# A change to a kernel

A Trainium2 kernel in raw Bass. Each change is traced through the code before it is run; then its result is given, and at the end why.

## The inputs

The reference program's inputs, by name, type and shape:

~~~text
L0_attn_x: float32 [4, 512, 128]
L0_attn_Wq: float32 [128, 128]
L0_attn_bq: float32 [128]
L0_attn_Wk: float32 [128, 128]
L0_attn_bk: float32 [128]
L0_attn_Wv: float32 [128, 128]
L0_attn_bv: float32 [128]
L0_ffn_W_enc: float32 [128, 256]
L0_ffn_b_enc: float32 [256]
L0_ffn_W_s2c: float32 [256, 64]
L0_ffn_b_s2c: float32 [64]
L0_ffn_Wr: float32 [64, 8]
L0_ffn_br: float32 [8]
L0_ffn_W1: float32 [8, 64, 128]
L0_ffn_b1: float32 [8, 128]
L0_ffn_W2: float32 [8, 128, 64]
L0_ffn_b2: float32 [8, 64]
L0_ffn_W_c2s: float32 [64, 256]
L0_ffn_b_c2s: float32 [256]
L0_ffn_W_dec: float32 [256, 128]
L0_ffn_b_dec: float32 [128]
L0_ffn_ln_g: float32 [128]
L0_ffn_ln_b: float32 [128]
~~~

## The kernel

This version passes the check below. Parts that the changes do not touch are left out, as marked.

~~~python
from contextlib import ExitStack
import concourse.bass as bass
from concourse import mybir
ALU = mybir.AluOpType
ACT = mybir.ActivationFunctionType
AX_X = mybir.AxisListType.X
F32 = mybir.dt.float32
BF16 = mybir.dt.bfloat16
U32 = mybir.dt.uint32
P = 128
EPS = 1e-5
WARM_UP = 6
def attention_moe_block(
    nc: bass.Bass,
    x, Wq, bq, Wk, bk, Wv, bv,
    W_enc, b_enc, W_s2c, b_s2c, Wr, br, W1, b1, W2, b2,
    W_c2s, b_c2s, W_dec, b_dec, ln_g, ln_b,
    out,
):
    B, S, D = x.shape
    H = W_enc.shape[1]
    M = W_s2c.shape[1]
    E = Wr.shape[1]
    EH = W1.shape[2]
    T = S // P
    TH = T // 2
    SH = S // 2
    HC = H // P
    assert D == P and EH == P and M == 64 and E == 8 and T * D == 512 and HC == 2
    SCALE = float(D) ** -0.5
    R_ENC, R_C2S, R_B1 = 0, HC, 2 * HC
    R_S2C = R_B1 + E
    ROWS = R_S2C + 1
    x_dram = x.rearrange("b (p t) d -> b p t d", t=T)
    out_dram = out.rearrange("b (p t) d -> b p t d", t=T)
    gates_dram = [nc.dram_tensor(f"gates{b}", [E, S], F32) for b in range(B)]
    with ExitStack() as ctx:
        def sb(name, shape, dt=F32):
            return ctx.enter_context(nc.sbuf_tensor(name, shape, dt))
        def psum(name, shape):
            return ctx.enter_context(nc.psum_tensor(name, shape, F32))
        def sem(name):
            return ctx.enter_context(nc.semaphore(name))
# ... lines 44 to 68 left out
        br_all = sb("br_all", [P, E])
# ... lines 70 to 116 left out
        logits = sb("logits", [P, 2, T, E])
# ... lines 118 to 138 left out
        LN_X, LN_ATT, LN_MID, LN_DEC, LN_Z = range(5)
        HALVES = [(0, TH), (TH, T)]
        def parts(n, b):
            if n in (LN_ATT, LN_MID):
                return HALVES
            if n == LN_X:
                return HALVES if b < 2 else [(0, T)]
            return HALVES if b == B - 1 else [(0, T)]
        def parts_done(n, b, i):
            return sum(len(parts(n, k)) for k in range(b)) + i + 1
# ... lines 149 to 158 left out
        ps_t = psum("ps_t", [P, S])
        ps_o = psum("ps_o", [P, 2, S])
        ps_ac = psum("ps_ac", [P, 3, S])
        ps_a = ps_ac[:, 0]
        ps_c = ps_ac[:, 1:3]
        def xnT_halves(b):
            return [(ps_a, 0, S)] if b else [(ps_a, 0, SH), (ps_t, SH, S)]
        def y_halves(b):
            return [(ps_a, 0, S)] if b else [(ps_o[:, 0], 0, SH), (ps_o[:, 1], SH, S)]
        def cont_bank(b):
            return ps_a if b else ps_t
        def hT_bank(b):
            return ps_o[:, 0] if b == B - 1 else ps_a
        def attn_out(t):
            return ps_o[:, t // TH, t % TH * P:(t % TH + 1) * P]
        def enc_bank(b, c):
            return (ps_c if b in (0, 2) else ps_o)[:, c]
        def logit_banks(b):
            return ps_c if b in (0, 2) else ps_o
        HIDDEN_BANKS = [(ps_s, ps_c, ps_s, ps_c), (ps_s, ps_c, ps_o, ps_s), (ps_o, ps_s, ps_c, ps_o)]
        FETCHES = [(0, 1), (1, 2), (2, 4), (4, 6), (6, 8)]
        FETCH_OF = [j for j, (e0, e1) in enumerate(FETCHES) for _ in range(e0, e1)]
        def hidden_banks(b, e):
            banks = HIDDEN_BANKS[min(max(b - 1, 0), 2)][e // 2]
            return banks[:, :, e % 2 * SH:(e % 2 + 1) * SH]
        def spikes2_bank(b, h, c):
            return (ps_s if b == B - 1 and c else ps_c)[:, h, c * SH:(c + 1) * SH]
        def token_halves(ap):
            return ap.rearrange("p (h s) -> p h s", h=2)
        def decoded_bank(b, t):
            if b == B - 1:
                return ps_o[:, 0] if t >= TH else ps_t
            return ps_a
        def decoded(b, t):
            return decoded_bank(b, t)[:, t * P:(t + 1) * P]
        def c2s_done(b, c):
            return b + 1 + (c if b == B - 1 else 0)
        def scaled_bank(h):
            return ps_o[:, 1] if h else ps_a
# ... lines 198 to 244 left out
        pe_moe = sem("pe_moe")
# ... lines 246 to 254 left out
        a_exp = sem("a_exp")
        a_pT = sem("a_pT")
# ... lines 257 to 259 left out
        a_cont = sem("a_cont")
        a_e2 = sem("a_e2")
        a_moe = sem("a_moe")
        a_c2s = sem("a_c2s")
# ... lines 264 to 283 left out
        v_logit = sem("v_logit")
# ... lines 285 to 298 left out
        def _(sp):
            def row(vec, n=1):
                return vec.rearrange("(a d) -> a d", a=n)
# ... lines 302 to 328 left out
            def store(b, i):
                t0, t1 = parts(LN_Z, b)[i]
                if b < 2:
                    sp.wait_ge(g_out, b + 1)
                else:
                    sp.wait_ge(v_out, T * (b - 2) + t1)
                sp.dma_start(out_dram[b, :, t0:t1], x_out[:, b, t0:t1]).then_inc(d_out, 16)
            for b in range(B):
                sp.wait_ge(v_gate_blocks, b + 1)
                sp.dma_start(gates_dram[b].ap().rearrange("e (t j r) -> j (e t) r", t=T, r=32),
                             gate_blocks[:, b % 2]).then_inc(d_gate_out[b], 16)
                sp.wait_ge(d_gate_out[b], 16)
                if b >= 2:
                    sp.wait_ge(v_gated, E * (b - 1))
                    sp.wait_ge(pe_moe, b - 1)
                else:
                    sp.wait_ge(g_zero_rows, 4)
                sp.dma_start(gateT[0:E, b % 2], gates_dram[b].ap()).then_inc(d_gateT[b % 2], 16)
                for j, (e0, e1) in enumerate(FETCHES):
                    sp.dma_start(gate_all[:, b % 2, e0:e1],
                                 gates_dram[b].ap()[e0:e1].partition_broadcast(P)).then_inc(d_gate_in[b % 2][j], 16)
# ... lines 350 to 368 left out
            def inverse_std(n, b, i):
                t0, t1 = parts(n, b)[i]
                part = (slice(None), n, b % 2, slice(t0, t1))
                pool.wait_ge(v_veps[n], parts_done(n, b, i) + (n == LN_Z and b == B - 1 and i == 1))
                nc.gpsimd.tensor_tensor(rstd[part], var_eps[part], minus_half[:, t0:t1], ALU.pow).then_inc(g_rstd[n], 1)
            def minus_means(b):
                pool.wait_ge(g_rstd[LN_Z], b + 1)
                pool.wait_ge(v_mean, b + 1)
                nc.gpsimd.tensor_tensor(mean_rstd[:, b % 2], minus_mean[:, b % 2], rstd[:, LN_Z, b % 2],
                                        ALU.mult).then_inc(g_mean, 1)
            def z_add(b):
                pool.wait_ge(a_zn, T * (b + 1))
                nc.gpsimd.tensor_tensor(x_out[:, b], zn[:, b % 2], x_mid[:, b], ALU.add).then_inc(g_out, 1)
# ... lines 382 to 444 left out
        def _(act):
            def w_out():
                act.wait_ge(pe_wqk, 1)
                act.wait_ge(d_qk_bias, 32)
                for i in range(2):
                    nc.scalar.activation(w_qkT[:, i], ps_c[:, 0, i * D:(i + 1) * D], ACT.Identity,
                                         bias=b_qk[:, i:i + 1], scale=float(P)).then_inc(a_wqk, 1)
            def w_a_out():
                act.wait_ge(pe_wa, 1)
                nc.scalar.activation(w_a[:, :], ps_c[:, 1, 0:D], ACT.Identity, scale=SCALE / P ** 2).then_inc(a_wa, 1)
# ... lines 455 to 463 left out
            def y_out(b):
                for i, (bank, s0, s1) in enumerate(y_halves(b)):
                    act.wait_ge(pe_y, b + i + (b > 0) + 1)
                    nc.scalar.activation(yT[:, b % 2, s0:s1], bank[:, s0:s1], ACT.Identity).then_inc(a_y, 1)
            def values_out(b):
                act.wait_ge(pe_v, b + 1)
                nc.scalar.activation(v[:, b % 2], (ps_a[:, :] if b else ps_o[:, 1]).rearrange("p (t d) -> p t d", t=T),
                                     ACT.Identity).then_inc(a_v, 1)
            def exps(b, t):
                act.wait_ge(v_max, T * b + t + 1)
                nc.scalar.activation(probs[:, b % 2, t], ps_s[:, t % 2], ACT.Exp, bias=neg_max[:, b % 2, t:t + 1],
                                     accum_out=prob_sum[:, b % 2, t:t + 1]).then_inc(a_exp, 1)
            def pT_out(b, t):
                act.wait_ge(pe_pT, T * b + t + 1)
                nc.scalar.activation(probsT[:, b % 2, t], ps_t[:, :].rearrange("p (k q) -> p k q", k=T),
                                     ACT.Identity).then_inc(a_pT, 1)
            def attn_squares(b, h):
                act.wait_ge(pe_o, 2 * b + h + 1)
                for t in range(TH * h, TH * (h + 1)):
                    nc.scalar.activation(squares[:, b % 2, t], attn_out(t), ACT.Square,
                                         accum_out=square_sum[:, b % 2, t:t + 1]).then_inc(a_square, 1)
            def hT_out(b):
                act.wait_ge(pe_hT, b + 1)
                nc.scalar.activation(hT[:, b % 2], hT_bank(b)[:, :], ACT.Identity).then_inc(a_hT, 1)
            def spike(b, c):
                act.wait_ge(pe_enc, HC * b + c + 1)
                nc.scalar.activation(spikes[:, b % 2, c], enc_bank(b, c), ACT.Tanh,
                                     bias=bias_half[:, c:c + 1], scale=0.5).then_inc(a_enc, 1)
            def cont_out(b):
                act.wait_ge(pe_cont, b + 1)
                if b == 0:
                    act.wait_ge(v_bcont, 1)
                nc.scalar.activation(cont[:, b % 2], cont_bank(b)[:, 0:SH], ACT.Identity, bias=b_cont[:, :]).then_inc(a_cont, 1)
            def second_exp(b):
                act.wait_ge(v_diff, b + 1)
                nc.scalar.activation(e2[:, b % 2], top_diff[:, b % 2], ACT.Exp).then_inc(a_e2, 1)
            def moe_out(b):
                act.wait_ge(pe_moe, b + 1)
                nc.scalar.activation(moeT[:, b % 2], ps_t[:, 0:SH], ACT.Identity).then_inc(a_moe, 1)
            def spike2(b, c):
                act.wait_ge(pe_c2s, c2s_done(b, c))
                nc.scalar.activation(spikes2[:, b % 2, c].rearrange("p (h s) -> p h s", h=2),
                                     ps_c[:, :, c * SH:(c + 1) * SH], ACT.Tanh,
                                     bias=bias_half[:, HC + c:HC + c + 1], scale=0.5).then_inc(a_c2s, 1)
            def spike2_last(h, c):
                b = B - 1
                act.wait_ge(pe_c2s, c2s_done(b, c))
                nc.scalar.activation(spikes2[:, b % 2, c, h * SH:(h + 1) * SH], spikes2_bank(b, h, c),
                                     ACT.Tanh, bias=bias_half[:, HC + c:HC + c + 1], scale=0.5).then_inc(a_c2s, 1)
            def dec_square(b, i):
                if b in (0, B - 1):
                    act.wait_ge(pe_dec, parts_done(LN_DEC, b, i))
                else:
                    act.wait_ge(v_z1, parts_done(LN_DEC, b, i))
                for t in range(*parts(LN_DEC, b)[i]):
                    nc.scalar.activation(dec_squares[:, b % 2, t], decoded(b, t), ACT.Square,
                                         accum_out=dec_square_sum[:, b % 2, t:t + 1]).then_inc(a_dec_square, 1)
            def z_norm(b):
                act.wait_ge(g_mean, b + 1)
                act.wait_ge(g_rstd[LN_Z], b + 1)
                for t in range(T):
                    nc.scalar.activation(zn[:, b % 2, t], z[:, b % 2, t], ACT.Identity, bias=mean_rstd[:, b % 2, t:t + 1],
                                         scale=rstd[:, LN_Z, b % 2, t:t + 1]).then_inc(a_zn, 1)
            def z_square():
                act.wait_ge(v_z, T * (B - 1) + TH)
                for t in range(TH + 1):
                    if t == TH:
                        act.wait_ge(v_z, T * (B - 1) + TH + 1)
                    nc.scalar.activation(z_squares[:, t], z[:, (B - 1) % 2, t], ACT.Square,
                                         accum_out=z_square_sum[:, t:t + 1]).then_inc(a_z_square, 1)
# ... lines 534 to 555 left out
            values_out(1)
            exps(1, 0)
            pT_out(0, 3)
            exps(1, 1)
            pT_out(1, 0)
            attn_squares(0, 1)
            exps(1, 2)
            pT_out(1, 1)
            exps(1, 3)
            pT_out(1, 2)
            attn_squares(1, 0)
            act.wait_ge(v_bias2, 2)
            hT_out(0)
            pT_out(1, 3)
# ... lines 570 to 594 left out
            cont_out(1)
            exps(3, 1)
            moe_out(0)
            hT_out(2)
            second_exp(1)
            pT_out(3, 0)
            spike2(0, 0)
            spike2(0, 1)
            exps(3, 2)
            pT_out(3, 1)
            exps(3, 3)
            pT_out(3, 2)
            attn_squares(3, 0)
            spike(2, 0)
            pT_out(3, 3)
            spike(2, 1)
            attn_squares(3, 1)
            cont_out(2)
            second_exp(2)
            dec_square(0, 0)
            moe_out(1)
            hT_out(3)
            spike2(1, 0)
            spike2(1, 1)
            spike(3, 0)
            spike(3, 1)
            cont_out(3)
            second_exp(3)
            z_norm(0)
            dec_square(1, 0)
            moe_out(2)
            for c in range(HC):
# ... lines 627 to 637 left out
        def _(pe):
            def fold_qk():
                pe.wait_ge(g_centre, 2)
                pe.wait_ge(d_qk, 32)
                for i in range(2):
                    mm = nc.tensor.matmul(ps_c[:, 0, i * D:(i + 1) * D], w_qkv[:, i], centre[:, :],
                                          start=True, stop=True)
                mm.then_inc(pe_wqk, 1)
            def fold_v():
                pe.wait_ge(d_wv, 32)
                nc.tensor.matmul(ps_s[:, 1, 0:D], centre[:, :], w_qkv[:, 2], start=True, stop=False)
            def fold_bv():
                nc.tensor.matmul(ps_s[:, 1, 0:D], inv_row[:, :], bv_row[:, :], start=False, stop=True).then_inc(pe_wv, 1)
            def fold_a():
                pe.wait_ge(a_wqk, 2)
                nc.tensor.matmul(ps_c[:, 1, 0:D], w_qkT[:, 0], w_qkT[:, 1], start=True, stop=True).then_inc(pe_wa, 1)
            def warm_up(count):
                for _ in range(count):
                    nc.tensor.matmul(ps_t[:, :], zeros[:, 0:P], zeros[:, :], start=True, stop=True)
# ... lines 657 to 670 left out
            def project_y(b):
                if b == 0:
                    pe.wait_ge(a_wa, 1)
                for i, (bank, s0, s1) in enumerate(y_halves(b)):
                    pe.wait_ge(a_xnT, b + i + (b > 0) + 1)
                    nc.tensor.matmul(bank[:, s0:s1], w_a[:, :], xnT[:, b % 2, s0:s1],
                                     start=True, stop=True).then_inc(pe_y, 1)
            def project_v(b):
                if b == 0:
                    pe.wait_ge(v_wv, 3)
                    pe.wait_ge(a_y, 2)
                else:
                    pe.wait_ge(a_y, b + 2)
                for t in range(T):
                    mm = nc.tensor.matmul((ps_a if b else ps_o[:, 1])[:, t * P:(t + 1) * P],
                                          xnT[:, b % 2, t * P:(t + 1) * P], wv[:, :], start=True, stop=True)
                mm.then_inc(pe_v, 1)
            def scores(b, t):
                if b == 0 and t == 0:
                    pe.wait_ge(a_xnT, 2)
                if b == 0:
                    pe.wait_ge(a_y, t // TH + 1)
                elif t == 0:
                    pe.wait_ge(a_y, b + 2)
                if b == 0 and t == 1:
                    pe.wait_ge(v_wv, 3)
                if b == B - 1 and t < 2:
                    pe.wait_ge(v_gated, 6)
                elif T * b + t >= 2:
                    pe.wait_ge(a_exp, T * b + t - 1)
                nc.tensor.matmul(ps_s[:, t % 2], yT[:, b % 2, t * P:(t + 1) * P], xnT[:, b % 2],
                                 start=True, stop=True).then_inc(pe_s, 1)
            def turn_probs(b, t):
                pe.wait_ge(a_exp, T * b + t + 1)
                if T * b + t >= 1:
                    pe.wait_ge(a_pT, T * b + t)
                if t == 0 and b == 2:
                    pe.wait_ge(a_cont, 1)
                if t == 0 and b == B - 1:
                    pe.wait_ge(a_moe, 1)
                for k in range(T):
                    mm = nc.tensor.transpose(ps_t[:, k * P:(k + 1) * P], probs[:, b % 2, t, k * P:(k + 1) * P],
                                             ident[:, :])
                mm.then_inc(pe_pT, 1)
            def attend(b, t):
                pe.wait_ge(a_pT, T * b + t + 1)
                if t == 0:
                    pe.wait_ge(a_v, b + 1)
                if b >= 1 and t % TH == 0:
                    pe.wait_ge(v_mid, T * (b - 1) + t + TH)
                if b == B - 1 and t == 0:
                    pe.wait_ge(v_logit, B - 2)
                for k in range(T):
                    mm = nc.tensor.matmul(attn_out(t), probsT[:, b % 2, t, k], v[:, b % 2, k],
                                          start=(k == 0), stop=(k == T - 1))
                if t % TH == TH - 1:
                    mm.then_inc(pe_o, 1)
            def turn_h(b):
                pe.wait_ge(v_hn, T * (b + 1))
                if b < 2:
                    pe.wait_ge(a_v, b + 2)
                elif b == 2:
                    pe.wait_ge(a_cont, b)
                for t in range(T):
                    mm = nc.tensor.transpose(hT_bank(b)[:, t * P:(t + 1) * P], hn[:, b % 2, t], ident[:, :])
                mm.then_inc(pe_hT, 1)
            def encode(b, c):
                pe.wait_ge(a_hT, b + 1)
                if c == 0:
                    if b == 0:
                        pe.wait_ge(d_enc, 16)
                        pe.wait_ge(v_bias, 1)
                        pe.wait_ge(v_b2, 1)
                    elif b == 1:
                        pe.wait_ge(v_mid, T * (b + 2))
                    elif b == 2:
                        pe.wait_ge(a_c2s, HC)
                nc.tensor.matmul(enc_bank(b, c), w_enc[:, c * P:(c + 1) * P], hT[:, b % 2],
                                 start=True, stop=True).then_inc(pe_enc, 1)
            def to_cont(b):
                if b == 0:
                    pe.wait_ge(a_pT, 2 * T)
                elif b == 1:
                    pe.wait_ge(a_v, B)
                elif b == 2:
                    pe.wait_ge(a_hT, B - 1)
                else:
                    pe.wait_ge(v_z1, 1)
                    pe.wait_ge(a_dec_square, T)
                for c in range(HC):
                    pe.wait_ge(a_enc, HC * b + c + 1)
                    for h in range(2):
                        mm = nc.tensor.matmul(cont_bank(b)[h * M:(h + 1) * M, 0:SH], w_s2c[:, c],
                                              spikes[:, b % 2, c, h * SH:(h + 1) * SH],
                                              start=(c == 0), stop=(c == HC - 1))
                mm.then_inc(pe_cont, 1)
            def route(b):
                pe.wait_ge(a_cont, b + 1)
                if b == 0:
                    pe.wait_ge(d_router, 48)
                for u in range(TH):
                    for h in range(2):
                        half = slice(h * M, (h + 1) * M)
                        mm = nc.tensor.matmul(logit_banks(b)[:, h, u * E:(u + 1) * E],
                                              cont[half, b % 2, u * P:(u + 1) * P], w_r[half, :], start=True, stop=True)
                mm.then_inc(pe_logit, 1)
            def hidden_pair(b, p):
                if b == 0 and p == 0:
                    pe.wait_ge(d_w1, 32)
                if b < 2:
                    if p == 1:
                        pe.wait_ge(v_bdec, 1)
                        pe.wait_ge(v_logit, 2 * b + 1)
                        pe.wait_ge(a_c2s, HC * b)
                    if p >= 2:
                        pe.wait_ge(v_gated, E * b + 2 * (p - 1))
                elif b == 2:
                    if p == 0:
                        pe.wait_ge(v_gated, E + 6)
                    elif p == 1:
                        pe.wait_ge(a_c2s, HC * b)
                    elif p == 2:
                        pe.wait_ge(v_logit, B)
                    else:
                        pe.wait_ge(v_gated, E * b + 2)
                elif p == 2:
                    pe.wait_ge(a_c2s, HC * b)
                else:
                    pe.wait_ge(v_gated, {0: E * 2 + 6, 1: E * 3, 3: E * 3 + 2}[p])
                for e in range(2 * p, 2 * p + 2):
                    for h in range(2):
                        half = slice(h * M, (h + 1) * M)
                        mm = nc.tensor.matmul(hidden_banks(b, e)[:, h], w1[half, e], cont[half, b % 2],
                                              start=True, stop=True)
                mm.then_inc(pe_h, 1)
            def expert_biases(b):
                pe.wait_ge(d_gateT[b % 2], 16 * (b // 2 + 1))
                if b == 0:
                    pe.wait_ge(v_b2, 1)
                    pe.wait_ge(d_w2, 32)
                if b + 2 < B:
                    pe.wait_ge(a_pT, T * (b + 3))
                else:
                    pe.wait_ge(a_moe, b)
                for h in range(2):
                    nc.tensor.matmul(ps_t[h * M:(h + 1) * M, 0:SH], b2_plus[:, :], gateT[:, b % 2, h * SH:(h + 1) * SH],
                                     start=True, stop=False)
            def expert_out(b, e):
                pe.wait_ge(v_gated, E * b + e + 1)
                for h in range(2):
                    mm = nc.tensor.matmul(ps_t[h * M:(h + 1) * M, 0:SH], w2[:, e], gated[:, e, h * SH:(h + 1) * SH],
                                          start=False, stop=(e == E - 1))
                if e == E - 1:
                    mm.then_inc(pe_moe, 1)
            def to_spikes(b):
                pe.wait_ge(a_moe, b + 1)
                if b == 0:
                    pe.wait_ge(d_c2s, 32)
                for c in range(HC):
                    for h in range(2):
                        half = slice(h * M, (h + 1) * M)
                        mm = nc.tensor.matmul(spikes2_bank(b, h, c), w_c2s[half, c * P:(c + 1) * P],
                                              moeT[half, b % 2], start=True, stop=True)
                    if b == B - 1 or c == HC - 1:
                        mm.then_inc(pe_c2s, 1)
            def decode_bias(b, t0, t1):
                nc.tensor.matmul(decoded_bank(b, t0)[:, t0 * P:t1 * P].rearrange("p (t d) -> p t d", d=D),
                                 ones_bf[:, :], b_dec_stack[:, :].unsqueeze(1).to_broadcast([P, t1 - t0, D]),
                                 start=True, stop=False)
            def decode_part(b, i):
                t0, t1 = parts(LN_DEC, b)[i]
                if b == 2:
                    pe.wait_ge(v_z1, parts_done(LN_DEC, 1, 0))
                    pe.wait_ge(a_dec_square, T * b)
                if b < B - 1 or i == 0:
                    decode_bias(b, t0, t1)
                for c in range(HC):
                    pe.wait_ge(a_c2s, HC * b + HC * i + c + 1)
                    for t in range(t0, t1):
                        mm = nc.tensor.matmul(decoded(b, t), spikes2[:, b % 2, c, t * P:(t + 1) * P], w_dec[:, c],
                                              start=False, stop=(c == HC - 1 and t == t1 - 1))
                mm.then_inc(pe_dec, 1)
            def scaled_bias(h):
                t0, t1 = HALVES[h]
                if h == 0:
                    pe.wait_ge(g_bz, 7)
                    pe.wait_ge(a_dec_square, T * (B - 1))
                nc.tensor.matmul(scaled_bank(h)[:, t0 * P:t1 * P].rearrange("p (t d) -> p t d", d=D), ones_bf[:, :],
                                 b_z_stack[:, :].unsqueeze(1).to_broadcast([P, t1 - t0, D]), start=True, stop=False)
# ... lines 860 to 867 left out
                mm.then_inc(pe_scaled, 1)
            def decode(b, t):
                if b == 0 and t == 0:
                    pe.wait_ge(v_bdec, 7)
                if t == 0:
                    pe.wait_ge(a_c2s, HC * (b + 1))
                if t == 0:
                    pe.wait_ge(a_cont, b + 3)
                last = any(t == t1 - 1 for _, t1 in parts(LN_DEC, b))
                for t0, t1 in parts(LN_DEC, b):
                    if t == t0:
                        decode_bias(b, t0, t1)
                for c in range(HC):
                    mm = nc.tensor.matmul(decoded(b, t), spikes2[:, b % 2, c, t * P:(t + 1) * P], w_dec[:, c],
                                          start=False, stop=(last and c == HC - 1))
                if last:
                    mm.then_inc(pe_dec, 1)
# ... lines 885 to 896 left out
            pe.wait_ge(d_rows, 16 * 5)
            nc.tensor.transpose(ps_c[:, 0, 0:ROWS], bias_rows[:, :], ident[0:ROWS, 0:ROWS]).then_inc(pe_bias, 1)
            turn_probs(0, 0)
            scores(0, 2)
# ... lines 901 to 940 left out
            to_cont(0)
            scores(2, 0)
            route(0)
            scores(2, 1)
            project_v(2)
            pe.wait_ge(v_wdec, 8)
            pe.wait_ge(v_logit, 1)
            for c in range(HC):
                mm = nc.tensor.matmul(ps_c[:, 0, 0:D], ones[:, :], w_dec[:, c], start=(c == 0), stop=(c == HC - 1))
            mm.then_inc(pe_bdec, 1)
            turn_probs(2, 0)
            scores(2, 2)
            attend(2, 0)
# ... lines 954 to 974 left out
            scores(3, 1)
            to_cont(1)
            for e in range(4, E):
                expert_out(0, e)
            route(1)
            turn_h(2)
            to_spikes(0)
            turn_probs(3, 0)
            scores(3, 2)
            attend(3, 0)
            turn_probs(3, 1)
            scores(3, 3)
            attend(3, 1)
            turn_probs(3, 2)
            encode(2, 0)
            attend(3, 2)
            turn_probs(3, 3)
            encode(2, 1)
            attend(3, 3)
            hidden_pair(1, 0)
            to_cont(2)
            expert_biases(1)
            expert_out(1, 0)
            route(2)
            expert_out(1, 1)
            hidden_pair(1, 1)
            decode(0, 0)
            decode(0, 1)
            hidden_pair(1, 2)
            expert_out(1, 2)
            expert_out(1, 3)
            decode(0, 2)
            decode(0, 3)
            hidden_pair(1, 3)
            expert_out(1, 4)
            expert_out(1, 5)
            hidden_pair(2, 0)
            expert_out(1, 6)
            expert_out(1, 7)
            turn_h(3)
            to_spikes(1)
            expert_biases(2)
            encode(3, 0)
            encode(3, 1)
            expert_out(2, 0)
            expert_out(2, 1)
            to_cont(3)
            hidden_pair(2, 1)
            route(3)
            decode(1, 0)
            decode(1, 1)
            expert_out(2, 2)
            hidden_pair(2, 2)
            decode(1, 2)
            decode(1, 3)
            hidden_pair(2, 3)
            expert_out(2, 3)
            expert_out(2, 4)
            expert_out(2, 5)
            hidden_pair(3, 0)
            expert_out(2, 6)
            expert_out(2, 7)
            hidden_pair(3, 1)
            to_spikes(2)
            expert_biases(3)
            decode_part(2, 0)
            hidden_pair(3, 2)
            expert_out(3, 0)
            expert_out(3, 1)
            hidden_pair(3, 3)
            for e in range(2, E):
                expert_out(3, e)
            decode_bias(3, TH, T)
            for h in range(2):
                scaled_bias(h)
# ... lines 1050 to 1055 left out
        def _(dve):
# ... lines 1057 to 1067 left out
            def normed(n, b, i, source, result, done):
                t0, t1 = parts(n, b)[i]
                dve.wait_ge(g_rstd[n], parts_done(n, b, i))
                for t in range(t0, t1):
                    nc.vector.tensor_scalar(result(t), source(t), mean_var[:, n, b % 2, t, 0:1], inv(n, b, t),
                                            ALU.subtract, ALU.mult).then_inc(done, 1)
            def inv(n, b, t):
                return rstd[:, n, b % 2, t:t + 1]
            def x_stats(b, i=0):
                dve.wait_ge(d_x[b][0 if b else i], 16)
                statistics(LN_X, b, i, lambda t: x_in[:, b, t])
            def x_norm(b):
                for i in range(len(parts(LN_X, b))):
                    normed(LN_X, b, i, lambda t: x_in[:, b, t], lambda t: xn[:, b % 2, t], v_xn)
            def row_max(b, t):
                dve.wait_ge(pe_s, T * b + t + 1)
                nc.vector.tensor_reduce(neg_max[:, b % 2, t:t + 1], ps_s[:, t % 2], AX_X, ALU.max,
                                        negate=True).then_inc(v_max, 1)
            def attn_var(b, h):
                dve.wait_ge(a_exp, T * b + TH * (h + 1))
                part = slice(TH * h, TH * (h + 1))
                nc.vector.scalar_tensor_tensor(eps_term[:, b % 2, part], prob_sum[:, b % 2, part], EPS,
                                               prob_sum[:, b % 2, part], ALU.mult, ALU.mult).then_inc(v_epst, 1)
                dve.wait_ge(v_epst, 2 * b + h + 1)
                dve.wait_ge(a_square, T * b + TH * (h + 1))
                nc.vector.scalar_tensor_tensor(var_eps[:, LN_ATT, b % 2, part], square_sum[:, b % 2, part], 1.0 / D,
                                               eps_term[:, b % 2, part], ALU.mult,
                                               ALU.add).then_inc(v_veps[LN_ATT], 1)
            def mid_stats(b, h):
                dve.wait_ge(g_rstd[LN_ATT], parts_done(LN_ATT, b, h))
                for t in range(TH * h, TH * (h + 1)):
                    nc.vector.scalar_tensor_tensor(x_mid[:, b, t], attn_out(t), inv(LN_ATT, b, t), x_in[:, b, t],
                                                   ALU.mult, ALU.add).then_inc(v_mid, 1)
                dve.wait_ge(v_mid, T * b + TH * (h + 1))
                statistics(LN_MID, b, h, lambda t: x_mid[:, b, t])
            def mid_norm(b, h):
                normed(LN_MID, b, h, lambda t: x_mid[:, b, t], lambda t: hn[:, b % 2, t], v_hn)
            def router_top(b):
                i = b % 2
                dve.wait_ge(pe_logit, b + 1)
                if b == 0:
                    dve.wait_ge(d_router, 48)
                nc.vector.tensor_tensor(logits[:, i].rearrange("p (r u) e -> p r u e", r=2),
                                        logit_banks(b)[:, :, 0:2 * E].rearrange("p r (u e) -> p r u e", u=2),
                                        br_all[:, :].unsqueeze(1).unsqueeze(1).to_broadcast([P, 2, 2, E]),
                                        ALU.add).then_inc(v_logit, 1)
                dve.wait_ge(v_logit, b + 1)
                for t in range(T):
                    nc.vector.max(top[:, i, t], logits[:, i, t]).then_inc(v_top, 1)
                dve.wait_ge(v_top, T * (b + 1))
                nc.vector.tensor_tensor(top_diff[:, i], top[:, i, :, 1], top[:, i, :, 0],
                                        ALU.subtract).then_inc(v_diff, 1)
            def router_index(b):
                i = b % 2
                for t in range(T):
                    nc.vector.max_index(top_no[:, i, t], top[:, i, t], logits[:, i, t]).then_inc(v_topno, 1)
            def router_weights(b):
                i = b % 2
# ... lines 1126 to 1133 left out
                dve.wait_ge(a_e2, b + 1)
                nc.vector.tensor_scalar(e_sum[:, i], e2[:, i], 1.0, None, ALU.add).then_inc(v_gate, 1)
                dve.wait_ge(v_gate, count + 3)
                nc.vector.reciprocal(w_first[:, i], e_sum[:, i]).then_inc(v_gate, 1)
                dve.wait_ge(v_gate, count + 4)
                nc.vector.tensor_tensor(w_second[:, i], e2[:, i], w_first[:, i], ALU.mult).then_inc(v_gate, 1)
            def router_blocks(b):
                i = b % 2
                count = 9 * b
                def wide(w):
                    return w[:, i].unsqueeze(2).to_broadcast([P, T, E])
# ... lines 1145 to 1148 left out
                nc.vector.tensor_tensor(gate[:, i].rearrange("p e t -> p t e"), pick1[:, i], pick2[:, i],
                                        ALU.add).then_inc(v_gate, 2)
                dve.wait_ge(v_gate, count + 9)
                if b >= 2:
                    dve.wait_ge(d_gate_out[b - 2], 16)
                nc.vector.transpose(gate_blocks[:, i], gate[:, i].rearrange("p e t -> p (e t)")).then_inc(v_gate_blocks, 1)
            def router_gates(b):
                router_weights(b)
                router_blocks(b)
            def gate_hidden(b, e):
                dve.wait_ge(pe_h, E // 2 * b + e // 2 + 1)
                dve.wait_ge(d_gate_in[b % 2][FETCH_OF[e]], 16 * (b // 2 + 1))
                if e == 0 and b >= 1:
                    dve.wait_ge(pe_moe, b)
                nc.vector.scalar_tensor_tensor(token_halves(gated[:, e]), hidden_banks(b, e), b1_minus[:, e:e + 1],
                                               token_halves(gate_all[:, b % 2, e]),
                                               ALU.max, ALU.mult).then_inc(v_gated, 1)
            def dec_scale(b, i):
                t0, t1 = parts(LN_DEC, b)[i]
                dve.wait_ge(pe_dec, parts_done(LN_DEC, b, i))
                if b == 0:
                    dve.wait_ge(a_dec_square, T)
                    dve.wait_ge(d_ln, 32)
                nc.vector.tensor_tensor(z1[:, b % 2, t0:t1],
                                        decoded_bank(b, t0)[:, t0 * P:t1 * P].rearrange("p (t d) -> p t d", d=D),
                                        g_all[:, :].unsqueeze(1).to_broadcast([P, t1 - t0, D]),
                                        ALU.mult).then_inc(v_z1, 1)
            def dec_var(b, i):
                t0, t1 = parts(LN_DEC, b)[i]
                dve.wait_ge(a_dec_square, T * b + t1)
                nc.vector.tensor_scalar(var_eps[:, LN_DEC, b % 2, t0:t1], dec_square_sum[:, b % 2, t0:t1], 1.0 / D, EPS,
                                        ALU.mult, ALU.add).then_inc(v_veps[LN_DEC], 1)
            def z_scale(b, i):
                t0, t1 = parts(LN_Z, b)[i]
                decoded_part = [end for _, end in parts(LN_DEC, b)].index(t1)
                dve.wait_ge(g_rstd[LN_DEC], parts_done(LN_DEC, b, decoded_part))
                dve.wait_ge(v_z1, parts_done(LN_DEC, b, decoded_part))
                for t in range(t0, t1):
                    nc.vector.scalar_tensor_tensor(z[:, b % 2, t], z1[:, b % 2, t], inv(LN_DEC, b, t), b_all[:, :],
                                                   ALU.mult, ALU.add).then_inc(v_z, 1)
            def z_stats(b, i):
                dve.wait_ge(v_z, T * b + parts(LN_Z, b)[i][1])
                statistics(LN_Z, b, i, lambda t: z[:, b % 2, t])
            def scaled_weights():
                dve.wait_ge(g_scaled, 2)
                sources = [w_scaled[:, c] for c in range(HC)] + [b_scaled[:, :], b_all[:, :]]
                results = [w_z[:, c] for c in range(HC)] + [b_z[:, :], b_centred[:, :]]
                for k, source in enumerate(sources):
                    nc.vector.bn_stats(scaled_stats[:, k], source).then_inc(v_scaled, 1)
                dve.wait_ge(v_scaled, HC + 2)
                for k in range(HC + 2):
                    nc.vector.bn_aggr(scaled_mean[:, k], scaled_stats[:, k]).then_inc(v_scaled, 1)
                dve.wait_ge(v_scaled, 2 * (HC + 2))
                for k, (source, result) in enumerate(zip(sources, results)):
                    nc.vector.tensor_scalar(result, source, scaled_mean[:, k, 0:1], None, ALU.subtract).then_inc(v_scaled, 1)
            def z_last(h):
                b = B - 1
                dve.wait_ge(g_rstd[LN_DEC], parts_done(LN_DEC, b, h))
                dve.wait_ge(pe_scaled, h + 1)
                dve.wait_ge(v_scaled, 3 * (HC + 2))
                for t in range(*HALVES[h]):
                    nc.vector.scalar_tensor_tensor(z[:, b % 2, t], scaled_bank(h)[:, t * P:(t + 1) * P], inv(LN_DEC, b, t),
                                                   b_centred[:, :], ALU.mult, ALU.add).then_inc(v_z, 1)
            def z_last_var(t0, t1):
                dve.wait_ge(a_z_square, t1)
                nc.vector.tensor_scalar(var_eps[:, LN_Z, (B - 1) % 2, t0:t1], z_square_sum[:, t0:t1], 1.0 / D, EPS,
                                        ALU.mult, ALU.add).then_inc(v_veps[LN_Z], 1)
# ... lines 1216 to 1225 left out
            def z_means(b, i):
                t0, t1 = parts(LN_Z, b)[i]
                nc.vector.tensor_scalar(minus_mean[:, b % 2, t0:t1], mean_var[:, LN_Z, b % 2, t0:t1, 0], -1.0, None,
                                        ALU.mult).then_inc(v_mean, 1)
            def z_centre(b):
                for t in range(T):
                    nc.vector.tensor_scalar(zn[:, b % 2, t], z[:, b % 2, t], mean_var[:, LN_Z, b % 2, t, 0:1], None,
                                            ALU.subtract).then_inc(v_zn, 1)
            def z_add(b, i):
                dve.wait_ge(g_rstd[LN_Z], parts_done(LN_Z, b, i))
                for t in range(*parts(LN_Z, b)[i]):
                    if b < B - 1:
                        dve.wait_ge(v_zn, t + 1)
                    nc.vector.scalar_tensor_tensor(x_out[:, b, t], (zn if b < B - 1 else z)[:, b % 2, t], inv(LN_Z, b, t),
                                                   x_mid[:, b, t], ALU.mult, ALU.add).then_inc(v_out, 1)
# ... lines 1241 to 1342 left out
            router_index(1)
            router_gates(1)
            row_max(3, 2)
            row_max(3, 3)
            scaled_weights()
            attn_var(3, 0)
            mid_stats(3, 0)
            gate_hidden(1, 0)
            attn_var(3, 1)
            gate_hidden(1, 1)
            router_top(2)
            router_index(2)
            gate_hidden(1, 2)
            gate_hidden(1, 3)
            router_gates(2)
            gate_hidden(1, 4)
            gate_hidden(1, 5)
            mid_stats(3, 1)
            gate_hidden(1, 6)
            gate_hidden(1, 7)
            mid_norm(3, 0)
            mid_norm(3, 1)
            dec_var(0, 0)
            gate_hidden(2, 0)
            gate_hidden(2, 1)
            dec_scale(0, 0)
            z_scale(0, 0)
            z_stats(0, 0)
# ... lines 1371 to 1375 left out
            for e in range(3, 6):
                gate_hidden(2, e)
            dec_scale(1, 0)
            gate_hidden(2, 6)
            gate_hidden(2, 7)
            dec_var(1, 0)
            gate_hidden(3, 0)
            gate_hidden(3, 1)
            z_scale(1, 0)
            z_stats(1, 0)
            z_means(1, 0)
            for e in range(2, E):
                gate_hidden(3, e)
                if e == 3:
                    dec_scale(2, 0)
                if e == 5:
                    dec_var(2, 0)
            z_scale(2, 0)
            z_stats(2, 0)
            z_centre(2)
            z_add(2, 0)
# ... lines 1397 to 1405 left out
_INS = ["L0_attn_x", "L0_attn_Wq", "L0_attn_bq", "L0_attn_Wk", "L0_attn_bk", "L0_attn_Wv", "L0_attn_bv",
# ... lines 1407 to 1409 left out
def kernel(**inputs):
# ... lines 1411 to 1416 left out
    for name in _INS:
        a = _np.ascontiguousarray(inputs[name])
        arrays[f"in_{name}"] = a
        args.append(nc.dram_tensor(f"in_{name}", a.shape, _mybir.dt.from_np(a.dtype), kind="ExternalInput").ap())
    shape = tuple(inputs["L0_attn_x"].shape)
    args.append(nc.dram_tensor("out", shape, _mybir.dt.float32, kind="ExternalOutput").ap())
# ... lines 1423 to 1426 left out
~~~

## The check

Each version is built for the chip and then run in the instruction-level simulator with its race detector on. The run must end, and the outputs must be finite and agree with the reference within bounds. A version can fail by a data race, a semaphore race, a deadlock, NaN or inf, wrong values, a read of memory that it has not written, or a refusal by the build. The simulator fills memory that was never written with NaN and refuses most reads of bytes that still belong to an earlier tile. The race detector takes semaphore waits and drains, with what follows from them, as order. Queue order serves between TensorE's matmuls and transposes, except in the row-tile case below; on another engine it does not order a compute instruction's write after an earlier compute instruction's read, whatever the distance. It also counts as data races, when nothing orders them, two engines on one PSUM bank and 32-partition quadrant, reads included; two matmuls from different row tiles of one tiling mode into one bank and quadrant; and two Pool instructions in which different Q7 cores both read or both write the same 16 partitions, the cores being counted from each operand's start partition. A wait on an engine's compute instruction covers its earlier compute instructions. Most reads of SBUF or PSUM bytes last written under another tensor's name are refused, padding included.

## Change 1, to the kernel above

~~~diff
--- before.py
+++ after.py
@@ -173,8 +173,10 @@
             return ps_o[:, t // TH, t % TH * P:(t % TH + 1) * P]
         def enc_bank(b, c):
             return (ps_c if b in (0, 2) else ps_o)[:, c]
-        def logit_banks(b):
-            return ps_c if b in (0, 2) else ps_o
+        def logit_bank(b, h):
+            if b == 2:
+                return ps_a if h else ps_t
+            return (ps_o if b % 2 else ps_c)[:, h]
         HIDDEN_BANKS = [(ps_s, ps_c, ps_s, ps_c), (ps_s, ps_c, ps_o, ps_s), (ps_o, ps_s, ps_c, ps_o)]
         FETCHES = [(0, 1), (1, 2), (2, 4), (4, 6), (6, 8)]
         FETCH_OF = [j for j, (e0, e1) in enumerate(FETCHES) for _ in range(e0, e1)]
@@ -340,7 +342,7 @@
                 sp.wait_ge(d_gate_out[b], 16)
                 if b >= 2:
                     sp.wait_ge(v_gated, E * (b - 1))
-                    sp.wait_ge(pe_moe, b - 1)
+                    sp.wait_ge(pe_moe, E * (b - 1))
                 else:
                     sp.wait_ge(g_zero_rows, 4)
                 sp.dma_start(gateT[0:E, b % 2], gates_dram[b].ap()).then_inc(d_gateT[b % 2], 16)
@@ -498,7 +500,7 @@
                 act.wait_ge(v_diff, b + 1)
                 nc.scalar.activation(e2[:, b % 2], top_diff[:, b % 2], ACT.Exp).then_inc(a_e2, 1)
             def moe_out(b):
-                act.wait_ge(pe_moe, b + 1)
+                act.wait_ge(pe_moe, E * (b + 1))
                 nc.scalar.activation(moeT[:, b % 2], ps_t[:, 0:SH], ACT.Identity).then_inc(a_moe, 1)
             def spike2(b, c):
                 act.wait_ge(pe_c2s, c2s_done(b, c))
@@ -559,8 +561,8 @@
             exps(1, 1)
             pT_out(1, 0)
             attn_squares(0, 1)
+            pT_out(1, 1)
             exps(1, 2)
-            pT_out(1, 1)
             exps(1, 3)
             pT_out(1, 2)
             attn_squares(1, 0)
@@ -598,26 +600,26 @@
             hT_out(2)
             second_exp(1)
             pT_out(3, 0)
-            spike2(0, 0)
-            spike2(0, 1)
+            spike(2, 0)
             exps(3, 2)
             pT_out(3, 1)
             exps(3, 3)
+            spike(2, 1)
             pT_out(3, 2)
             attn_squares(3, 0)
-            spike(2, 0)
             pT_out(3, 3)
-            spike(2, 1)
+            cont_out(2)
             attn_squares(3, 1)
-            cont_out(2)
+            spike2(0, 0)
             second_exp(2)
+            spike2(0, 1)
             dec_square(0, 0)
+            hT_out(3)
             moe_out(1)
-            hT_out(3)
+            spike(3, 0)
+            spike(3, 1)
             spike2(1, 0)
             spike2(1, 1)
-            spike(3, 0)
-            spike(3, 1)
             cont_out(3)
             second_exp(3)
             z_norm(0)
@@ -719,7 +721,7 @@
                 if b >= 1 and t % TH == 0:
                     pe.wait_ge(v_mid, T * (b - 1) + t + TH)
                 if b == B - 1 and t == 0:
-                    pe.wait_ge(v_logit, B - 2)
+                    pe.wait_ge(v_logit, 2 * (B - 2))
                 for k in range(T):
                     mm = nc.tensor.matmul(attn_out(t), probsT[:, b % 2, t, k], v[:, b % 2, k],
                                           start=(k == 0), stop=(k == T - 1))
@@ -743,8 +745,6 @@
                         pe.wait_ge(v_b2, 1)
                     elif b == 1:
                         pe.wait_ge(v_mid, T * (b + 2))
-                    elif b == 2:
-                        pe.wait_ge(a_c2s, HC)
                 nc.tensor.matmul(enc_bank(b, c), w_enc[:, c * P:(c + 1) * P], hT[:, b % 2],
                                  start=True, stop=True).then_inc(pe_enc, 1)
             def to_cont(b):
@@ -768,19 +768,23 @@
                 pe.wait_ge(a_cont, b + 1)
                 if b == 0:
                     pe.wait_ge(d_router, 48)
+                elif b == 2:
+                    pe.wait_ge(a_pT, T * B)
                 for u in range(TH):
                     for h in range(2):
                         half = slice(h * M, (h + 1) * M)
-                        mm = nc.tensor.matmul(logit_banks(b)[:, h, u * E:(u + 1) * E],
+                        mm = nc.tensor.matmul(logit_bank(b, h)[:, u * E:(u + 1) * E],
                                               cont[half, b % 2, u * P:(u + 1) * P], w_r[half, :], start=True, stop=True)
                 mm.then_inc(pe_logit, 1)
             def hidden_pair(b, p):
                 if b == 0 and p == 0:
                     pe.wait_ge(d_w1, 32)
-                if b < 2:
+                if b == 1 and p == 0:
+                    pe.wait_ge(a_exp, T * B)
+                elif b < 2:
                     if p == 1:
                         pe.wait_ge(v_bdec, 1)
-                        pe.wait_ge(v_logit, 2 * b + 1)
+                        pe.wait_ge(v_logit, 2 * (b + 1))
                         pe.wait_ge(a_c2s, HC * b)
                     if p >= 2:
                         pe.wait_ge(v_gated, E * b + 2 * (p - 1))
@@ -790,7 +794,7 @@
                     elif p == 1:
                         pe.wait_ge(a_c2s, HC * b)
                     elif p == 2:
-                        pe.wait_ge(v_logit, B)
+                        pe.wait_ge(v_logit, 2 * B)
                     else:
                         pe.wait_ge(v_gated, E * b + 2)
                 elif p == 2:
@@ -808,8 +812,10 @@
                 if b == 0:
                     pe.wait_ge(v_b2, 1)
                     pe.wait_ge(d_w2, 32)
-                if b + 2 < B:
+                if b == 0:
                     pe.wait_ge(a_pT, T * (b + 3))
+                elif b == 1:
+                    pe.wait_ge(v_logit, 2 * B - 1)
                 else:
                     pe.wait_ge(a_moe, b)
                 for h in range(2):
@@ -820,8 +826,7 @@
                 for h in range(2):
                     mm = nc.tensor.matmul(ps_t[h * M:(h + 1) * M, 0:SH], w2[:, e], gated[:, e, h * SH:(h + 1) * SH],
                                           start=False, stop=(e == E - 1))
-                if e == E - 1:
-                    mm.then_inc(pe_moe, 1)
+                mm.then_inc(pe_moe, 1)
             def to_spikes(b):
                 pe.wait_ge(a_moe, b + 1)
                 if b == 0:
@@ -871,8 +876,10 @@
                     pe.wait_ge(v_bdec, 7)
                 if t == 0:
                     pe.wait_ge(a_c2s, HC * (b + 1))
-                if t == 0:
-                    pe.wait_ge(a_cont, b + 3)
+                if b == 0 and t == 0:
+                    pe.wait_ge(v_logit, 2 * (B - 1))
+                elif t == 0:
+                    pe.wait_ge(a_cont, B)
                 last = any(t == t1 - 1 for _, t1 in parts(LN_DEC, b))
                 for t0, t1 in parts(LN_DEC, b):
                     if t == t0:
@@ -944,7 +951,7 @@
             scores(2, 1)
             project_v(2)
             pe.wait_ge(v_wdec, 8)
-            pe.wait_ge(v_logit, 1)
+            pe.wait_ge(v_logit, 2)
             for c in range(HC):
                 mm = nc.tensor.matmul(ps_c[:, 0, 0:D], ones[:, :], w_dec[:, c], start=(c == 0), stop=(c == HC - 1))
             mm.then_inc(pe_bdec, 1)
@@ -978,69 +985,59 @@
                 expert_out(0, e)
             route(1)
             turn_h(2)
-            to_spikes(0)
             turn_probs(3, 0)
             scores(3, 2)
+            encode(2, 0)
             attend(3, 0)
             turn_probs(3, 1)
             scores(3, 3)
+            encode(2, 1)
             attend(3, 1)
             turn_probs(3, 2)
-            encode(2, 0)
+            hidden_pair(1, 0)
             attend(3, 2)
             turn_probs(3, 3)
-            encode(2, 1)
+            to_cont(2)
             attend(3, 3)
-            hidden_pair(1, 0)
-            to_cont(2)
+            route(2)
+            to_spikes(0)
             expert_biases(1)
             expert_out(1, 0)
-            route(2)
             expert_out(1, 1)
             hidden_pair(1, 1)
-            decode(0, 0)
-            decode(0, 1)
             hidden_pair(1, 2)
-            expert_out(1, 2)
-            expert_out(1, 3)
-            decode(0, 2)
-            decode(0, 3)
+            for t in range(T):
+                decode(0, t)
+            for e in range(2, 6):
+                expert_out(1, e)
             hidden_pair(1, 3)
-            expert_out(1, 4)
-            expert_out(1, 5)
             hidden_pair(2, 0)
+            turn_h(3)
             expert_out(1, 6)
             expert_out(1, 7)
-            turn_h(3)
+            encode(3, 0)
+            encode(3, 1)
             to_spikes(1)
             expert_biases(2)
-            encode(3, 0)
-            encode(3, 1)
             expert_out(2, 0)
             expert_out(2, 1)
             to_cont(3)
             hidden_pair(2, 1)
             route(3)
-            decode(1, 0)
-            decode(1, 1)
-            expert_out(2, 2)
+            for t in range(T):
+                decode(1, t)
             hidden_pair(2, 2)
-            decode(1, 2)
-            decode(1, 3)
             hidden_pair(2, 3)
-            expert_out(2, 3)
-            expert_out(2, 4)
-            expert_out(2, 5)
+            for e in range(2, E):
+                expert_out(2, e)
             hidden_pair(3, 0)
-            expert_out(2, 6)
-            expert_out(2, 7)
             hidden_pair(3, 1)
             to_spikes(2)
             expert_biases(3)
+            expert_out(3, 0)
+            expert_out(3, 1)
             decode_part(2, 0)
             hidden_pair(3, 2)
-            expert_out(3, 0)
-            expert_out(3, 1)
             hidden_pair(3, 3)
             for e in range(2, E):
                 expert_out(3, e)
@@ -1107,11 +1104,12 @@
                 dve.wait_ge(pe_logit, b + 1)
                 if b == 0:
                     dve.wait_ge(d_router, 48)
-                nc.vector.tensor_tensor(logits[:, i].rearrange("p (r u) e -> p r u e", r=2),
-                                        logit_banks(b)[:, :, 0:2 * E].rearrange("p r (u e) -> p r u e", u=2),
-                                        br_all[:, :].unsqueeze(1).unsqueeze(1).to_broadcast([P, 2, 2, E]),
-                                        ALU.add).then_inc(v_logit, 1)
-                dve.wait_ge(v_logit, b + 1)
+                for h in range(2):
+                    nc.vector.tensor_tensor(logits[:, i, h * TH:(h + 1) * TH],
+                                            logit_bank(b, h)[:, 0:TH * E].rearrange("p (u e) -> p u e", u=TH),
+                                            br_all[:, :].unsqueeze(1).to_broadcast([P, TH, E]),
+                                            ALU.add).then_inc(v_logit, 1)
+                dve.wait_ge(v_logit, 2 * (b + 1))
                 for t in range(T):
                     nc.vector.max(top[:, i, t], logits[:, i, t]).then_inc(v_top, 1)
                 dve.wait_ge(v_top, T * (b + 1))
@@ -1158,8 +1156,8 @@
             def gate_hidden(b, e):
                 dve.wait_ge(pe_h, E // 2 * b + e // 2 + 1)
                 dve.wait_ge(d_gate_in[b % 2][FETCH_OF[e]], 16 * (b // 2 + 1))
-                if e == 0 and b >= 1:
-                    dve.wait_ge(pe_moe, b)
+                if b >= 1:
+                    dve.wait_ge(pe_moe, E * (b - 1) + e + 1)
                 nc.vector.scalar_tensor_tensor(token_halves(gated[:, e]), hidden_banks(b, e), b1_minus[:, e:e + 1],
                                                token_halves(gate_all[:, b % 2, e]),
                                                ALU.max, ALU.mult).then_inc(v_gated, 1)
@@ -1346,22 +1344,21 @@
             row_max(3, 3)
             scaled_weights()
             attn_var(3, 0)
+            gate_hidden(1, 0)
+            gate_hidden(1, 1)
             mid_stats(3, 0)
-            gate_hidden(1, 0)
-            attn_var(3, 1)
-            gate_hidden(1, 1)
             router_top(2)
             router_index(2)
+            router_gates(2)
+            attn_var(3, 1)
             gate_hidden(1, 2)
-            gate_hidden(1, 3)
-            router_gates(2)
-            gate_hidden(1, 4)
-            gate_hidden(1, 5)
             mid_stats(3, 1)
+            for e in range(3, 6):
+                gate_hidden(1, e)
+            mid_norm(3, 0)
+            mid_norm(3, 1)
             gate_hidden(1, 6)
             gate_hidden(1, 7)
-            mid_norm(3, 0)
-            mid_norm(3, 1)
             dec_var(0, 0)
             gate_hidden(2, 0)
             gate_hidden(2, 1)
@@ -1379,15 +1376,14 @@
             gate_hidden(2, 6)
             gate_hidden(2, 7)
             dec_var(1, 0)
-            gate_hidden(3, 0)
-            gate_hidden(3, 1)
+            for e in range(4):
+                gate_hidden(3, e)
             z_scale(1, 0)
             z_stats(1, 0)
             z_means(1, 0)
-            for e in range(2, E):
+            dec_scale(2, 0)
+            for e in range(4, E):
                 gate_hidden(3, e)
-                if e == 3:
-                    dec_scale(2, 0)
                 if e == 5:
                     dec_var(2, 0)
             z_scale(2, 0)
~~~

### Trace

1. The diff, in order.
- `logit_banks` becomes `logit_bank(b, h)`: b=2 uses ps_t and ps_a; the others keep ps_c or ps_o.
- SP and `moe_out`: `pe_moe` thresholds are scaled by E.
- ACT: `pT_out(1,1)` and `exps(1,2)` swap; the spikes, cont_out, spike2 and hT_out calls are reordered.
- `attend`: the `v_logit` threshold doubles. `encode`: the a_c2s wait for b=2 is removed.
- `route`: a_pT wait for b=2, new output banks. `hidden_pair`: an a_exp wait for (1,0), `v_logit` thresholds.
- `expert_biases(1)`: waits `v_logit` at `2 * B - 1`. `expert_out`: one `pe_moe` increment per expert.
- `decode`: waits on v_logit or a_cont. The PE bdec wait goes from 1 to 2.
- PE queue reordered. `router_top`: two adds, so two `v_logit` increments per batch.
- `gate_hidden`: per-expert `pe_moe` wait. DVE queue reordered.

2. Constants. `T * D == 512` with D=128 gives T=4 and S=512; E=8, HC=2. B follows from the calls: `scores(3,1)` and `decode_bias(3, TH, T)` are made, the SP loop covers `range(B)`, and the old `a_cont` wait in decode(1,0), `b + 3` = 4, is now spelled `B`. So B=4.

3. `pe_moe`. expert_out(b,e) leaves it at 8b+e+1. moe_out(0) waits 8, moe_out(1) 16. SP at b=2 waits 8, at b=3 waits 16, which covers all reads of the earlier gateT slot, expert_biases included, by PE order. gate_hidden(1,0) waits 1, (1,7) waits 8, (3,3) waits 20. Each names exactly the expert_out that last read `gated[:, e]`. Closed.

4. Does encode(2,·) still find ps_c free without a_c2s? to_spikes(0) now follows it on PE. The earlier ps_c readers are gate_hidden(0,6) and (0,7); expert_out(0,7) has waited `v_gated` 8 before encode(2,0). The bdec bank was released by `pe.wait_ge(v_bdec, 1)` in hidden_pair(0,1). Free. to_spikes(0) then overwrites ps_c after to_cont(2) has waited `a_enc` 5 and 6, so the spike reads are done.

5. hidden_pair(1,0) writes both ps_s banks after `a_exp` 16. exps(3,3) waits for v_max, so the row_max reads are covered too. On ACT, exps(3,3) needs scores(3,3), issued earlier on PE. spike(2,1) needs encode(2,1), also earlier. No cycle here.

6. hidden_pair(1,1) on ps_c waits `a_c2s` 2, covering spike2(0,·); its `v_logit` 4 means router_top(0) and (1) are done. Batch 2's logits no longer lie in ps_c, so 4 is enough. hidden_pair(1,2) waits v_gated 10, (1,3) waits 12, (2,0) waits 14: each covers the last readers of the same banks.

7. route(2). h=0 reads rows 0-63 and writes ps_t; h=1 reads rows 64-127 and writes ps_a, so the two row tiles use separate banks. ps_t was last read by pT_out(3,3): `a_pT` 16 closes it. ps_a was last read by cont_out(2): `a_cont` 3 closes it. The new add takes one PSUM input and a broadcast SBUF input, [P,2,8] each, which suits VectorE. Columns 0:16 are all written by the two u trips.

8. Now the release of those banks. router_top(b) increments `v_logit` twice:
- batch 0: 1, 2
- batch 1: 3, 4
- batch 2: 5 (the ps_t half), 6 (the ps_a half)
- batch 3: 7, 8

decode(0,0) waits `2 * (B - 1)` = 6, after both batch-2 reads, so ps_a is safe. hidden_pair(2,2) waits 8, after route(3), which precedes it on PE. The bdec wait at 2 needs only router_top(0).

9. What does expert_biases(1) wait for? Its line is `pe.wait_ge(v_logit, 2 * B - 1)`, i.e. 7. The ps_t read it must follow is increment 5. Value 7 is the first add of router_top(3). Can that run earlier? It begins `dve.wait_ge(pe_logit, b + 1)`, i.e. pe_logit 4. Each route increments once, so 4 needs route(3).

10. PE order after the change: `route(2)`, `to_spikes(0)`, `expert_biases(1)`, `expert_out(1, 0)`, ..., `to_cont(3)`, `hidden_pair(2, 1)`, `route(3)`. route(3) stands behind the wait. Attempt to escape: could `v_logit` have other increments? The printed ones are only those in router_top. The passing code waited for `v_logit, b + 1` immediately after its single add per batch, and for B=4 before reusing ps_o after router 3; both fit one increment per batch before the change. The omitted helper bodies concern other work and no unseen increment is assumed. With batches 0 to 2 done the semaphore stands at 6.

11. The cycle: PE holds expert_biases(1) until v_logit 7; DVE cannot do router_top(3)'s add until pe_logit 4; pe_logit 4 comes from route(3) behind expert_biases(1) on PE. DVE in fact stalls sooner, at gate_hidden(1,2), which needs `pe_h` 6 from hidden_pair(1,1), also behind the wait. The TensorE page of the Trainium skill allows only LDWEIGHTS to be pulled ahead; matmuls stay in program order, so route(3) cannot overtake.

12. Can something fail before that point? attend(3,0) waits v_logit 4 and v_mid 10, both reachable from batches 0 to 2. gate_hidden(1,0) and (1,1) before mid_stats(3,0) need hidden_pair(1,0), which waits only on exps. router_top(2) needs route(2), whose `a_pT` 16 depends on turn_probs(3,3), earlier on PE. cont_out(2) writes cont[0], whose readers route(0) and hidden_pair(0,·) are earlier on PE and covered by pe_cont 3. cont_out(2) before attn_squares(3,1) needs to_cont(2), before attend(3,3). None stops or races.

13. pT_out(1,1) before exps(1,2): turn_probs(1,1) waits a_exp 6, given by exps(1,1), and scores(1,3) also waits 6. The PE calls around them are left out; no printed wait forms a cycle.

14. Later queue parts: to_spikes(1) follows moe_out(1), hidden_pair(2,1) waits a_c2s 4, decode(1,0) waits a_cont 4, decode_part(2,0) keeps its v_z1 and a_dec_square waits. These look ordered but lie beyond the stall.

15. Weighing: no race was found in the executed prefix, while the 7 in expert_biases(1) cannot be reached on any schedule. The forecast is a deadlock, with PE parked at expert_biases(1) and v_logit at 6.

Verdict before the run: it deadlocks (chance of passing: 3 in 100).

### Result

The version deadlocked.

~~~text
DeadlockException: Deadlock detected!
simulate(): machine quiescent with 44 timeline(s) still parked — deadlock:
  core 0 I-111: parked on SemWait { wait: SyncWait { sync_type: semaphore, id: 224, ant_name: Some("v_gate_blocks"), wait_mode: sem_ge_imm, wait_value: Some(4), wait_reg: None }, receive_overhead_ns: 0 }
  core 0 I-1656: parked on SemWait { wait: SyncWait { sync_type: semaphore, id: 167, ant_name: Some("pe_h"), wait_mode: sem_ge_imm, wait_value: Some(6), wait_reg: None }, receive_overhead_ns: 11 }
  core 0 I-225: parked on SemWait { wait: SyncWait { sync_type: semaphore, id: 211, ant_name: Some("v_veps2"), wait_mode: sem_ge_imm, wait_value: Some(8), wait_reg: None }, receive_overhead_ns: 35 }
  core 0 I-427: parked on SemWait { wait: SyncWait { sync_type: semaphore, id: 170, ant_name: Some("pe_dec"), wait_mode: sem_ge_imm, wait_value: Some(1), wait_reg: None }, receive_overhead_ns: 8 }
[cut]
~~~

## Trying a fix

Steps 9 to 11 found it: `expert_biases(1)` waits for `v_logit` 7. The message shows the followers: `pe_h` 6 in DVE's `gate_hidden(1,2)`, `pe_dec` 1 in ACT's `dec_square(0,0)`, `v_veps2` 8 on Pool, `v_gate_blocks` 4 on SP. PE's own line is cut. The ps_t read is increment 5.

~~~diff
--- before.py
+++ after.py
@@ -816,5 +816,5 @@
                     pe.wait_ge(a_pT, T * (b + 3))
                 elif b == 1:
-                    pe.wait_ge(v_logit, 2 * B - 1)
+                    pe.wait_ge(v_logit, 2 * (B - 2) + 1)
                 else:
                     pe.wait_ge(a_moe, b)
~~~

Count 5 follows the DVE read of ps_t for batch 2 and needs only route(2), already ahead on PE. Increment 6 reads ps_a, which `decode(0,0)` guards with 6. The other printed `v_logit` thresholds fit two increments per batch. The risk is a fault in the later reordered queues: the printed waits for ps_a, ps_c, ps_o and `gated` appear to close, while the left-out DVE lines around router_top(3) stay unseen. Chance of passing: 91 in 100.

The patched version passed the check.

The run confirms that count 5 can be reached and that the later queues pass the simulator's check; the patched version was not run on a chip. The patch cures the fault, adds no order beyond the ps_t read and gives up nothing of the change. In the forecast, "needs only route(2)" is too narrow: on VectorE `router_top(2)` also stands behind `gate_hidden(1, 0)`, `gate_hidden(1, 1)` and `mid_stats(3, 0)`, whose TensorE producers are ahead of the wait too.

## Why change 1 failed

The deciding rule comes from the code: a wait must be reachable by increments that do not themselves depend on it. Before the change no logits lay in ps_t, and `expert_biases(1)` followed its last reader through `a_pT` 16, which depends on nothing queued behind it on TensorE.

A chip would hang too (not run): the TensorE page of the Trainium skill keeps matmuls in program order, and the semaphore can never reach 7.

The trace in hindsight. The forecast of a deadlock was right, and steps 9 to 11 decided it. Step 11 also named the VectorE park on `pe_h` 6, which the message confirms. Step 10 rested on the printed increments of `v_logit` only, with some helper bodies left out; the park and the one-line repair bear it out. The patched version passes the check, which settles for the simulator the doubts in steps 13 and 14 about the swapped `pT_out(1, 1)` and the later queue parts. No second fault showed.

To carry over. When an instruction is made to increment a semaphore several times per batch, recompute each rescaled wait as the count after the exact access it must follow, and check that the increment it names does not depend on an instruction queued behind the wait.
